# A change to a kernel

A Trainium2 kernel in raw Bass. Each change is traced through the code before it is run; then its result is given, and at the end why.

## The inputs

From the reference program:

~~~python
kernel_name = 'mk_gps_d2_gnn_r16_9a1049'
~~~

The reference program's inputs, by name, type and shape:

~~~text
x: float32 [3125, 256]
src: int32 [100000]
dst: int32 [100000]
edge_attr_128: float32 [100000, 128]
edge_type_8: int32 [100000]
node_type_4: int32 [3125]
L0_gnn_Wn: float32 [256, 256]
L0_gnn_bn: float32 [256]
L0_gnn_We: float32 [256, 128]
L0_gnn_be: float32 [256]
L0_gnn_attn: float32 [1, 1, 256]
L0_mix_w_qkv: float32 [768, 256, 5]
L0_mix_bn_gamma: float32 [768]
L0_mix_bn_beta: float32 [768]
L0_mix_w_dw: float32 [768, 1, 5]
L0_mix_w_pw: float32 [768, 32, 1]
L0_mix_w_res: float32 [256, 512, 1]
L0_mix_b_res: float32 [256]
L0_ffn_gate_w: float32 [256, 16]
L0_ffn_gate_b: float32 [16]
L0_ffn_w1: float32 [16, 256, 512]
L0_ffn_b1: float32 [16, 512]
L0_ffn_w2: float32 [16, 512, 256]
L0_ffn_b2: float32 [16, 256]
L0_ffn_gamma: float32 [256]
L0_ffn_beta: float32 [256]
L1_gnn_k_linears: float32 [4, 256, 256]
L1_gnn_q_linears: float32 [4, 256, 256]
L1_gnn_v_linears: float32 [4, 256, 256]
L1_gnn_a_linears: float32 [4, 256, 256]
L1_gnn_relation_att: float32 [8, 4, 64, 64]
L1_gnn_relation_msg: float32 [8, 4, 64, 64]
L1_gnn_relation_pri: float32 [8, 4]
L1_gnn_skip: float32 [4]
L1_mix_w_norm1: float32 [256]
L1_mix_w_qkv: float32 [256, 768]
L1_mix_w_out: float32 [256, 256]
L1_mix_b_out: float32 [256]
L1_mix_w_norm2: float32 [256]
L1_ffn_Wg: float32 [256, 8]
L1_ffn_bg: float32 [8]
L1_ffn_W1: float32 [8, 256, 512]
L1_ffn_b1: float32 [8, 512]
L1_ffn_W2: float32 [8, 512, 256]
L1_ffn_b2: float32 [8, 256]
~~~

## The kernel

This version passes the check below. Parts that the changes do not touch are left out, as marked.

~~~python
from contextlib import ExitStack
import math
import numpy as np
import concourse.bass as bass
from concourse import mybir
F32 = mybir.dt.float32
I32 = mybir.dt.int32
U32 = mybir.dt.uint32
BF16 = mybir.dt.bfloat16
ALU = mybir.AluOpType
ACT = mybir.ActivationFunctionType
X_AX = mybir.AxisListType.X
N = 3125
P = 125
NT = 25
D = 256
E = 100000
C = 784
EP = 128 * C
QC = C // 4
NTI = EP // 512
NS = NTI + NT - 1
WROW = 2052
MS = (2 * N + 16 * 127) // 128 * 128
NTS = (N + 4 * 127) // 128
RW = 260
BIG = 1.0e30
PADN = 4000
MX = float(np.float32(0.99999))
T0 = float(0.5 * math.log((1.0 + MX) / (1.0 - MX)))
BLK = [(500 * b, min(500, N - 500 * b)) for b in range(7)]
class Eng:
    def __init__(self, engine, sem):
        self.engine, self.sem, self.n, self.seen = engine, sem, 0, {}
    def wait(self, *tokens):
        for t in tokens:
            if t is None:
                continue
            if isinstance(t, list):
                self.wait(*t)
                continue
            s, v = t
            if self.seen.get(id(s), 0) < v:
                self.seen[id(s)] = v
                self.engine.wait_ge(s, v)
    def op(self, fn, *tokens):
        self.wait(*tokens)
        self.n += 1
        fn(self.engine).then_inc(self.sem, 1)
        return (self.sem, self.n)
    def chain(self, fns, *tokens):
        t = None
        for k, fn in enumerate(fns):
            t = self.op(fn, t) if k else self.op(fn, *tokens)
        return t
    def do(self, fn, *tokens):
        self.wait(*tokens)
        fn(self.engine)
    @property
    def now(self):
        return (self.sem, self.n)
class Chan:
    def __init__(self, sem):
        self.sem, self.n = sem, 0
    def dma(self, eng, out, in_, *tokens):
        eng.wait(*tokens)
        self.n += 16
        eng.engine.dma_start(out, in_).then_inc(self.sem, 16)
        return (self.sem, self.n)
    def dma125(self, eng, out, in_, *tokens):
        self.dma(eng, out[0:112], in_[0:112], *tokens)
        return self.dma(eng, out[112:P], in_[112:P])
    @property
    def now(self):
        return (self.sem, self.n)
class Ring:
    def __init__(self, bufs):
        self.bufs, self.free, self.k = bufs, [None] * len(bufs), 0
    def take(self):
        i = self.k % len(self.bufs)
        self.k += 1
        return i, self.bufs[i], self.free[i]
def build(nc, I, out):
    ctx = ExitStack()
    with ctx:
        nsem = [0]
        def sem():
            nsem[0] += 1
            return ctx.enter_context(nc.semaphore(f"s{nsem[0]}"))
        V, A, T, G, S = (Eng(e, sem()) for e in (nc.vector, nc.scalar, nc.tensor, nc.gpsimd, nc.sync))
        ENG = [V, A, T, G, S]
        chans = []
        def chan():
            chans.append(Chan(sem()))
            return chans[-1]
        def barrier():
            every = [e.now for e in ENG if e.n] + [c.now for c in chans if c.n]
            for e in ENG:
                e.wait(every)
        WIDE = 52800
        mem = ctx.enter_context(nc.sbuf_tensor("mem", [128, WIDE], F32))
        bank = [ctx.enter_context(nc.psum_tensor(f"bank{i}", [128, 512], F32)) for i in range(8)]
        class Arena:
            def __init__(self, at):
                self.at = at
            def get(self, *dims, parts=128, dt=None):
                n = int(np.prod(dims))
                v = mem[0:parts, self.at:self.at + n]
                self.at += n
                assert self.at <= WIDE, self.at
                if dt is not None:
                    v = v.bitcast(dt)
                if len(dims) == 2:
                    v = v.rearrange("p (a b) -> p a b", b=dims[1])
                if len(dims) == 3:
                    v = v.rearrange("p (a b c) -> p a b c", b=dims[1], c=dims[2])
                return v
        def dram(name, shape, dt=F32):
            return nc.dram_tensor(name, shape, dt).ap()
# ... lines 120 to 131 left out
        ys_d = dram("ys_d", [2 * N + MS, D])
        rie_d = dram("rie_d", [MS, 1], I32)
        def bc(ap, axis, n):
            v = ap.unsqueeze(axis)
            shape = list(v.shape)
            shape[axis] = n
            return v.to_broadcast(shape)
        def rowb(ap, off, n, parts=128):
            return bass.AP(ap.tensor, off, [[0, parts], [1, n]])
# ... lines 141 to 147 left out
        JV = top.get(NS)
        REG = top.get(3, NS, dt=I32)
        SAME = top.get(NS)
# ... lines 151 to 157 left out
        XAT = top.at
        X = top.get(NT, D, parts=P)
# ... lines 160 to 162 left out
        BASE = top.at
# ... lines 164 to 166 left out
        GRP = [range(g, g + 5) for g in range(0, NT, 5)]
# ... lines 168 to 172 left out
        t_ones = V.op(lambda e: e.memset(ones, 1.0))
        def ln_begin(g, src, eps, *tokens):
            a, b = g[0], g[-1] + 1
            for t in g:
                V.op(lambda e: e.bn_stats(st[:, t, :], src[:, t, :]), *tokens)
            for t in g:
                tk = V.op(lambda e: e.bn_aggr(mv[:, t, :], st[:, t, :]), V.now)
            tk = V.op(lambda e: e.tensor_scalar(rstd[:, a:b], mv[:, a:b, 1], eps, None, ALU.add), tk)
            return A.op(lambda e: e.activation(rstd[:, a:b], rstd[:, a:b], ACT.Sqrt), tk)
        def ln_end(g, dst, src, tok):
            a, b = g[0], g[-1] + 1
            tk = V.op(lambda e: e.reciprocal(rstd[:, a:b], rstd[:, a:b]), tok)
            tk = V.op(lambda e: e.scalar_tensor_tensor(mv[:, a:b, 0], mv[:, a:b, 0], -1.0, rstd[:, a:b], ALU.mult, ALU.mult), tk)
            return [A.op(lambda e: e.activation(dst[:, t, :], src[:, t, :], ACT.Identity, bias=mv[:, t, 0:1],
                                                scale=rstd[:, t:t + 1]), tk) for t in g]
        def ln_pipe(dst, src, eps, before):
            done, late = [], None
            for g in GRP:
                for t in g:
                    tk = before(t)
                now = (g, ln_begin(g, src, eps, tk))
                if late:
                    done += ln_end(late[0], dst, src, late[1])
                late = now
            return done + ln_end(late[0], dst, src, late[1])
        s2 = Arena(BASE)
        TT = s2.get(6, N)
        HQAT = s2.at
        HQ = s2.get(2, N)
# ... lines 202 to 253 left out
        def norm(t):
            ix, xn, fx = rx.take()
            xns[t] = (ix, xn, V.op(lambda e: e.tensor_scalar(xn, X[:, t, :], mv[:, t, 0:1], rstd[:, t:t + 1],
                                                             ALU.subtract, ALU.mult), trs, fx))
        def turn(t):
            ix, xn, t1 = xns.pop(t)
            ib, b, fb = rb.take()
            T.wait(c_in.now, fb, t1)
            for k in range(2):
                tp = T.op(lambda e: e.transpose(b[:, k * P:(k + 1) * P], xn[:, 128 * k:128 * k + 128], ident[0:P, 0:P]))
            rx.free[ix] = tp
            it, xt, ft = rt.take()
            rb.free[ib] = t3 = A.op(lambda e: e.activation(xt, b[:, 0:2 * P].rearrange("p (k n) -> p k n", k=2), ACT.Copy),
                                    tp, ft)
            xts[t] = (it, xt, t3)
# ... lines 269 to 284 left out
        GJ = s1t.get(NT - 1)
        GI = s1t.get(NT - 1, dt=I32)
# ... lines 287 to 289 left out
        TJ = s1t.get(NS)
# ... lines 291 to 295 left out
        def begun(j):
            return V.op(lambda e: e.tensor_scalar(under, dstF, float(P * j), None, ALU.is_lt, ALU.add,
                                                  accum_out=cnt[:, j - 1:j]), t_dst, V.now)
# ... lines 299 to 338 left out
        def slow(fns, *tokens):
            for k, fn in enumerate(fns):
                tk = V.op(fn, *(tokens if k == 0 else (V.now,)))
                if k % 4 == 3:
                    yield
            return tk
# ... lines 345 to 392 left out
        def pass1():
# ... lines 394 to 397 left out
            late = []
            def scores(k, i, g, tg):
                rg.free[i] = [rg.free[i], G.op(lambda e: e.tensor_copy(Pt[:, 4 * k:4 * k + 4], g[:, :, D + 1]), tg)]
            for k in range(QC):
                i, g, fg = rg.take()
                G.wait(fg)
                for c in range(4):
                    cg[i].n += 16
# ... lines 406 to 422 left out
            def load(k):
                i, b, fb = re.take()
                bf = b.rearrange("p a f -> p (a f)")
                def src(p0, n):
                    return bass.AP(ea.tensor, (C * p0 + 8 * k) * 128, [[C * 128, n], [1, 1024]])
                if k < full:
                    ce[i].dma(A, bf, src(0, 128), fb, tz)
                else:
                    ce[i].dma(A, bf[0:112], src(0, 112), fb, tz)
                    ce[i].dma(A, bf[112:127], src(112, 15))
                got[k] = (i, b, ce[i].now)
# ... lines 434 to 442 left out
        def mixer0():
# ... lines 444 to 457 left out
            FX = X
# ... lines 459 to 501 left out
            def ball(t):
                ih, h0, fh = rh.take()
                hs[t] = (ih, h0, A.op(lambda e: e.activation(h0, X[:, t, :], ACT.Identity, bias=nmr[:, t:t + 1],
                                                             scale=fac[:, t:t + 1]), tk, fh))
# ... lines 506 to 521 left out
            for _ in prep:
                pass
            T.wait(tHQ)
            tn = [None] * 6
            for oc in range(6):
# ... lines 527 to 559 left out
            rf = Ring([bank[4], bank[5]])
            def squares(ps, src, k, last, tok, mine):
                i, sq, f = rsq.take()
                n = src.shape[-1]
                ta = A.op(lambda e: e.activation(sq[:, 0:n], src, ACT.Square), f, tok)
                rsq.free[i] = mine[0] = T.op(lambda e: e.matmul(ps[:, 0:n], ones, sq[:, 0:n], start=k == 0, stop=k == last), ta)
                return ta
            def factor(ps, nb, n, mine, free):
                a = A.op(lambda e: e.activation(nb[0][:, 0:n], ps[:, 0:n], ACT.Sqrt), mine, free)
                t = V.chain([
                    lambda e: e.tensor_scalar(nb[0][:, 0:n], nb[0][:, 0:n], 1e-15, None, ALU.max),
                    lambda e: e.reciprocal(nb[1][:, 0:n], nb[0][:, 0:n]),
                    lambda e: e.scalar_tensor_tensor(nb[1][:, 0:n], nb[0][:, 0:n], T0, nb[1][:, 0:n], ALU.min, ALU.mult),
                ], a)
                return a, t
            def blocks(which, SB, RD, nb, psn):
                fnorm = fnb = fO = None
                mine = [None]
                for b in which:
                    l0, n = BLK[b]
                    tb = TT[:, :, l0:l0 + n]
                    T.wait(fnorm)
                    for oc in range(6):
                        ta = A.op(lambda e: e.activation(tb[:, oc, :], tb[:, oc, :], ACT.Relu, bias=bbi[:, oc:oc + 1],
# ... lines 584 to 589 left out
                    tT = V.op(lambda e: e.tensor_tensor(tb, tb, bc(nb[1][:, 0:n], 1, 6), ALU.mult), t)
                    T.wait(fnorm)
                    for oc in range(6):
                        i, ps, f = rb.take()
                        tm = T.op(lambda e: e.matmul(ps[:, 0:n], Wd[:, oc, :], tb[:, oc, :], start=True, stop=True), f, tT, twd)
                        if oc < 4:
                            tv = V.op(lambda e: e.tensor_scalar(SB[:, oc, 0:n], ps[:, 0:n], 0.0, None, ALU.max), tm, tconv, fO)
                        else:
                            tv = V.op(lambda e: e.tensor_copy(SB[:, oc, 0:n], ps[:, 0:n]), tm, tconv, fO)
                        squares(psn, tb[:, oc, :], 2 * oc, 11, tT, mine)
# ... lines 600 to 619 left out
                    for q in range(4):
                        i, ps, f = rb.take()
                        kk = tb[:, 2 + q, :] if q < 2 else SB[:, q, 0:n]
                        tm = T.op(lambda e: e.matmul(ps[:, 0:n], blk, kk, start=True, stop=True), f, c_in.now, tv if q == 0 else None)
                        tv = rb.free[i] = V.op(lambda e: e.tensor_tensor(vs[q], vs[q], ps[:, 0:n], ALU.mult), tm, t)
                        ta = A.op(lambda e: e.activation(RD[:, q, 0:n], vs[q], ACT.Square), tv)
                        yield
                    for m0 in range(0, n, P):
                        tile = (l0 + m0) // P
                        i, ps, f = rf.take()
                        T.wait(f, ta, tv, c_m.now)
                        for q in range(4):
                            T.op(lambda e: e.matmul(ps[0:P, 0:D], vs[q][:, m0:m0 + P], wres[:, q, :], start=q == 0, stop=q == 3))
# ... lines 633 to 643 left out
            while pair:
                for g in list(pair) if ahead <= 0 else pair[:1]:
                    if next(g, pair) is pair:
                        pair.remove(g)
# ... lines 648 to 650 left out
            XL = mem[0:P, BASE:BASE + NT * D].rearrange("p (t d) -> p t d", d=D)
            tx = c_x.dma125(A, XL, I["x"].rearrange("(t p) d -> p t d", p=P), A.now, V.now, T.now)
            a = A.op(lambda e: e.activation(ss3, ss3, ACT.Sqrt), tv2)
            t = V.chain([
                lambda e: e.tensor_scalar(ss3, ss3, 1e-15, None, ALU.max),
                lambda e: e.reciprocal(f3, ss3),
                lambda e: e.scalar_tensor_tensor(f3, ss3, T0, f3, ALU.min, ALU.mult),
# ... lines 658 to 664 left out
            a = A.op(lambda e: e.activation(ss4, ss4, ACT.Sqrt), a)
            t = V.op(lambda e: e.tensor_scalar(n4, ss4, 1e-15, None, ALU.max), a)
            a = A.op(lambda e: e.activation(f4, n4, ACT.Tanh), t)
            t = V.chain([
# ... lines 669 to 675 left out
        def run(*gens):
            parts = [[g, n, 0] for g, n in gens]
            while parts:
                p = min(parts, key=lambda p: p[2] / p[1])
                cost = next(p[0], p)
                if cost is p:
                    parts.remove(p)
                else:
                    p[2] += cost or 1
        run((pass1(), 196), (edge_logits(), 98), (mixer0(), 290))
        barrier()
        def softmax(z, ex, dst, ar, heads, tok):
# ... lines 688 to 703 left out
            tt1 = T.op(lambda e: e.transpose(cat[0:1, 128:256], dst[:, C - 1:C], ident))
            fd, ld, df, db, ca, cb, wk = (row[0:1, i, :] for i in range(7))
            wide = lambda i: row[0:1, i, :]
            t = V.chain([
                lambda e: e.tensor_copy(fd, cat[0:1, 0:128]),
                lambda e: e.tensor_copy(ld, cat[0:1, 128:256]),
                lambda e: e.tensor_tensor(wk, fd, ld, ALU.not_equal),
                lambda e: e.tensor_tensor(ca[:, 1:128], fd[:, 1:128], ld[:, 0:127], ALU.not_equal),
                lambda e: e.memset(ca[:, 0:1], 1.0),
                lambda e: e.tensor_copy(cb[:, 0:127], ca[:, 1:128]),
                lambda e: e.memset(cb[:, 127:128], 1.0),
                lambda e: e.tensor_tensor(df, wk, ca, ALU.add),
                lambda e: e.tensor_tensor(db, wk, cb, ALU.add),
                lambda e: e.tensor_scalar(df, df, -BIG, None, ALU.mult),
                lambda e: e.tensor_scalar(db, db, -BIG, None, ALU.mult),
# ... lines 719 to 722 left out
            for h in range(heads):
                zh, eh = z(h), ex(h)
                t1 = V.op(lambda e, zh=zh: e.tensor_tensor_scan(fw, pf, zh, 0.0, ALU.add, ALU.max), t, tpb, tlast)
                t2 = V.op(lambda e, zh=zh: e.tensor_tensor_scan(bw[:, ::-1], pb[:, ::-1], zh[:, ::-1], 0.0, ALU.add,
                                                                ALU.max))
                T.op(lambda e: e.transpose(cat[0:1, 0:128], fw[:, C - 1:C], ident), t1, t)
                tp = T.op(lambda e: e.transpose(cat[0:1, 128:256], bw[:, 0:1], ident), t2)
                sf, sb_ = wide(6), wide(7)
                tv = V.chain([
                    lambda e: e.tensor_tensor_scan(sf, df, cat[0:1, 0:128], 0.0, ALU.add, ALU.max),
                    lambda e: e.tensor_tensor_scan(sb_[:, ::-1], db[:, ::-1], cat[0:1, 128:256][:, ::-1], 0.0, ALU.add,
                                                   ALU.max),
                    lambda e: e.tensor_tensor(fd[:, 1:128], sf[:, 0:127], ca[:, 1:128], ALU.add),
                    lambda e: e.memset(fd[:, 0:1], -BIG),
# ... lines 737 to 741 left out
                tv = V.chain([
                    lambda e: e.tensor_copy(cols, bank[1][:, 0:2]),
                    lambda e: e.tensor_tensor(fw, fw, bw, ALU.max),
                    lambda e: e.tensor_scalar(uu, dst, dst[:, 0:1], -BIG, ALU.not_equal, ALU.mult),
                    lambda e: e.scalar_tensor_tensor(fw, uu, cols[:, 0:1], fw, ALU.add, ALU.max),
                    lambda e: e.tensor_scalar(uu, dst, dst[:, C - 1:C], -BIG, ALU.not_equal, ALU.mult),
                    lambda e: e.scalar_tensor_tensor(fw, uu, cols[:, 1:2], fw, ALU.add, ALU.max),
                    lambda e, zh=zh: e.tensor_tensor(fw, zh, fw, ALU.subtract),
                ], tm)
                tlast = A.op(lambda e, eh=eh: e.activation(eh, fw, ACT.Exp), tv)
            return tlast
        s3 = Arena(BASE + NT * D)
        zero = s3.get(D)
        chan().dma(A, xs_d.rearrange("(s p) d -> p s d", p=128), bc(zero, 1, MS // 128),
# ... lines 756 to 759 left out
        t = V.chain([
            lambda e: e.tensor_tensor(zz, Pt, tt, ALU.add),
            lambda e: e.tensor_scalar(zz, zz, wB[:, 128:129], None, ALU.add),
            lambda e: e.tensor_scalar(aa, zz, 0.01, None, ALU.mult),
            lambda e: e.tensor_tensor(aa, aa, zz, ALU.max),
            lambda e: e.tensor_copy(rec0[:, :, 0], dstF),
        ])
# ... lines 767 to 771 left out
        rid_v = rid_d.rearrange("(p s) a -> p (s a)", p=128)
        G.wait(c_rid.dma(A, rid_v, rid))
        for t in range(NT):
            c_rids.n += 16
# ... lines 776 to 779 left out
        def steps(acc, rows, rec, width, nrec, make, ar, tz, by_step):
# ... lines 781 to 789 left out
            q_v = rec.rearrange("(t p i) f -> t p (i f)", p=128, i=4)
            last = tz
            LAG = 2
            pend = {}
            def add(g):
                ps, w, tm, ip = pend.pop(g)
                reg = V.engine.value_load(REG[0:1, 0, g:g + 1], min_val=0, max_val=NT - 1)
                a = acc[:, bass.ds(reg, 1), 0:w].rearrange("p a c -> p (a c)")
                rp.free[ip] = V.op(lambda e: e.tensor_tensor(a, a, ps[0:P, 0:w], ALU.add), tm, last)
                return rp.free[ip]
            for g in range(NS):
                i, rb_, fr = rr.take()
                _, qb_, _ = rq.take()
                S.wait(fr)
                cr[i].n += 32
                def load(e, g=g, rb_=rb_, qb_=qb_, s=cr[i].sem):
                    t = e.value_load(REG[0:1, 1, g:g + 1], min_val=0, max_val=NTI - 1)
                    src = r_v[g] if by_step else r_v[bass.ds(t, 1), :, :].rearrange("a p c -> (a p) c")
                    e.dma_start(rb_.rearrange("p i d -> p (i d)"), src).then_inc(s, 16)
                    e.dma_start(qb_.rearrange("p i f -> p (i f)"),
                                q_v[bass.ds(t, 1), :, :].rearrange("a p c -> (a p) c")).then_inc(s, 16)
                S.do(load)
                tin = cr[i].now
                im, M, fm = rm.take()
                _, dd, _ = rdl.take()
                td = V.op(lambda e, g=g, dd=dd, qb_=qb_: e.tensor_scalar(dd, qb_[:, :, 0], JV[:, g:g + 1], None,
                                                                            ALU.subtract), tin, fm)
                lhs, rhs, tv = make(M, dd, rb_, qb_, td, tin)
                ip, ps, fp = rp.take()
                T.wait(tv, tin, fp)
                for k in range(4):
                    tm = T.op(lambda e, k=k, ps=ps, lhs=lhs, rhs=rhs: e.matmul(ps[0:P, 0:rhs(k).shape[-1]], lhs[:, k, :],
                                                                               rhs(k), start=k == 0, stop=k == 3))
                rm.free[im] = tm
                rr.free[i] = tm
                pend[g] = (ps, rhs(0).shape[-1], tm, ip)
                if g >= LAG:
                    last = add(g - LAG)
            for g in range(NS - LAG, NS):
                last = add(g)
            return last
        s3 = Arena(BASE)
        Y = s3.get(NT, D, parts=P)
        acc0 = s3.get(NT, RW, parts=P)
        tz = V.op(lambda e: e.memset(acc0, 0.0))
        def make0(M, dd, rb_, qb_, td, tin):
            for k in range(4):
                tv = V.op(lambda e, k=k: e.tensor_scalar(M[:, k, :], iota[:, 0:P], dd[:, k:k + 1], qb_[:, k, 1:2],
                                                         ALU.is_equal, ALU.mult), td)
            return M, (lambda k: rb_[:, k, 0:D + 1]), tv
        last = steps(acc0, hs_d, rec0_d, RW, 2, make0, s3, tz, False)
        den = s3.get(NT, parts=P)
        t = V.chain([
            lambda e: e.tensor_scalar(den, acc0[:, :, D], 1e-16, None, ALU.add),
            lambda e: e.reciprocal(den, den),
        ], last)
        def join(m):
            t1 = V.op(lambda e: e.tensor_scalar(acc0[:, m, 0:D], acc0[:, m, 0:D], den[:, m:m + 1], 0.0, ALU.mult, ALU.max), t)
            return V.op(lambda e: e.tensor_tensor(X[:, m, :], X[:, m, :], acc0[:, m, 0:D], ALU.add), t1)
        ty = ln_pipe(Y, X, 1e-5, join)
        def experts(ar, NE, y, ty, base, wall, b2, gw, gb, func, weighted, finish, between=None):
            nsl = (2 * N + NE * 127) // 128
            acc = ar.get(NT, D, parts=P)
            wb_ = [ar.get(WROW) for _ in range(4)]
            xb = [ar.get(2, D) for _ in range(4)]
            xTb = [ar.get(2, 128) for _ in range(2)]
            hTb = [ar.get(4, 128) for _ in range(2)]
            yb = [ar.get(D) for _ in range(16)]
            ride = ar.get(nsl, dt=I32)
            spare = ar.get(nsl)
            sr = ar.get(2, NT, parts=P)
            hf = ar.get(2, NT, parts=P)
            srI = ar.get(2, NT, parts=P, dt=I32)
            gb_ = [ar.get(2, D, parts=P) for _ in range(4)]
            yTb = [ar.get(2, P) for _ in range(3)]
            b2r = ar.get(D)
            gwc = ar.get(2, NE)
            gbB = ar.get(NE)
            lg = ar.get(NT, NE, parts=P)
            gate = ar.get(NT, NE, parts=P)
            oh1 = ar.get(NT, NE, parts=P)
            oh2 = ar.get(NT, NE, parts=P)
            cm = ar.get(NT, NE, parts=P)
            mx = ar.get(NT, 8, parts=P)
            mi = ar.get(NT, 8, parts=P, dt=U32)
            mf = ar.get(NT, 8, parts=P)
            wa = ar.get(NT, parts=P)
            wb = ar.get(NT, parts=P)
            sl = ar.get(2, NT, parts=P)
            slI = ar.get(2, NT, parts=P, dt=I32)
            esI = ar.get(nsl, parts=P, dt=I32)
            gTb = [ar.get(P) for _ in range(3)]
            cs = chan()
            cs.dma(A, b2r[0:NE, :], b2)
            cs.dma(A, gwc, gw.rearrange("(k p) n -> p k n", p=128))
            cs.dma(A, gbB, rowb(gb, 0, NE))
            tk = V.op(lambda e: e.tensor_scalar(spare, ones[:, 0:nsl], pid, float(nsl), ALU.mult, ALU.mult))
            tk = V.op(lambda e: e.tensor_tensor(spare, spare, iota[:, 0:nsl], ALU.add), tk)
            tk = V.op(lambda e: e.tensor_scalar(ride, spare, float(2 * N), None, ALU.add), tk)
            rie_v = rie_d[0:128 * nsl, :].rearrange("(p s) a -> p (s a)", p=128)
            cri, cris = chan(), chan()
            tri_ = cri.dma(A, rie_v, ride, tk)
            rt = Ring(bank[0:2])
            ry = Ring(yTb)
            yTs = {}
            def turn_y(t):
                i, b, f = rt.take()
                for k in range(2):
                    tp = T.op(lambda e: e.transpose(b[:, k * P:(k + 1) * P], y[:, t, 128 * k:128 * k + 128],
                                                    ident[0:P, 0:P]), f, ty[t])
                iy, yT, fy = ry.take()
                rt.free[i] = ta = A.op(lambda e: e.activation(
                    yT, b[:, 0:2 * P].rearrange("p (k n) -> p k n", k=2), ACT.Copy), tp, fy)
                yTs[t] = (iy, yT, ta)
            turn_y(0)
            for t in range(NT):
                if t + 1 < NT:
                    turn_y(t + 1)
                iy, yT, ta = yTs.pop(t)
                for k in range(2):
                    tm = T.op(lambda e: e.matmul(bank[2][0:P, NE * t:NE * t + NE], yT[:, k, :], gwc[:, k, :],
# ... lines 911 to 914 left out
            for t in range(NT):
                tk1 = V.op(lambda e, t=t: e.max(mx[:, t, :], lg[:, t, :]), tk)
            for t in range(NT):
                tk1 = V.op(lambda e, t=t: e.max_index(mi[:, t, :], mx[:, t, :], lg[:, t, :]), tk1)
# ... lines 919 to 940 left out
            csc = chan()
            G.wait(tl, ty)
            for t in range(NT):
                for k in range(2):
# ... lines 945 to 948 left out
            tsc = csc.now
            G.wait(tsr, tri_)
            for t in range(NT):
                for k in range(2):
                    cris.n += 16
                    G.do(lambda e: e.indirect_dma_start(
                        out=rie_d[0:128 * nsl, :], out_offset=bass.IndirectOffsetOnAxis(ap=srI[:, k, t:t + 1], axis=0),
                        in_=nid[:, k, t:t + 1], in_offset=None).then_inc(cris.sem, 16))
            tg = tl
            if weighted:
                tk = V.op(lambda e: e.tensor_tensor(wb, mx[:, :, 1], mx[:, :, 0], ALU.subtract), tl)
                tk = A.op(lambda e: e.activation(wb, wb, ACT.Exp), tk)
                tg = V.chain([
                    lambda e: e.tensor_scalar(wa, wb, 1.0, None, ALU.add),
                    lambda e: e.reciprocal(wa, wa),
                    lambda e: e.tensor_tensor(wb, wb, wa, ALU.mult),
                    lambda e: e.tensor_tensor(oh1, oh1, bc(wa, 2, NE), ALU.mult),
                    lambda e: e.tensor_tensor(oh2, oh2, bc(wb, 2, NE), ALU.mult),
                ], tk)
            tg = V.op(lambda e: e.tensor_tensor(gate, oh1, oh2, ALU.add), tg)
            rg2 = Ring(bank[5:8])
            rgt = Ring(gTb)
            gts = {}
            def turn_g(t):
                i, b, f = rg2.take()
                ig, gt, fg = rgt.take()
                tp = T.op(lambda e: e.transpose(b[0:NE, 0:P], gate[:, t, :], ident[0:P, 0:P]), tg, f)
                rg2.free[i] = A.op(lambda e: e.activation(gt[0:NE, :], b[0:NE, 0:P], ACT.Copy), tp, fg)
                gts[t] = (ig, gt, rg2.free[i])
            turn_g(0)
            for t in range(NT):
                if t + 1 < NT:
                    turn_g(t + 1)
                ig, gt, ta = gts.pop(t)
                i, b, f = rg2.take()
                rgt.free[ig] = tm = T.op(lambda e: e.matmul(b[0:P, 0:D], gt[0:NE, :], b2r[0:NE, :], start=True, stop=True),
                                         ta, f, cs.now)
                rg2.free[i] = tacc = V.op(lambda e: e.tensor_tensor(acc[:, t, :], b[0:P, 0:D], base[:, t, :], ALU.add), tm, ty)
            rw, rx, rxT, rh, ryb = Ring(wb_), Ring(xb), Ring(xTb), Ring(hTb), Ring(yb)
            cw = [chan() for _ in wb_]
# ... lines 989 to 994 left out
            xs_v = xs_d[0:128 * nsl, :].rearrange("(s p) d -> p s d", p=128)
            S.wait(ts)
            xt, wt, got, done = {}, {}, {}, {}
            def fetch(s):
                i, w, f = rw.take()
                S.wait(f)
                reg = S.engine.value_load(esI[0:1, s:s + 1], min_val=0, max_val=NE - 1)
                wt[s] = (i, w, cw[i].dma(S, w, wall[bass.ds(reg, 1), :, :].rearrange("a p c -> (a p) c")))
            def rows(s):
                i, x_, f = rx.take()
                n = min(2, nsl - s)
                got[s] = got[s + 1] = (i, x_, cx[i].dma(S, x_[:, 0:n, :], xs_v[:, s:s + n, :], f, tsc))
            def turn(s):
                i, x_, tin = got.pop(s)
                ib, b, f = rbt.take()
                for k in range(2):
                    tp = T.op(lambda e: e.transpose(b[:, 128 * k:128 * k + 128], x_[:, s % 2, 128 * k:128 * k + 128], ident),
                              tin, f)
                rx.free[i] = tp
                it, x_T, ft = rxT.take()
                rbt.free[ib] = tv = V.op(lambda e: e.tensor_copy(x_T, b[:, 0:256].rearrange("p (k n) -> p k n", k=2)), tp, ft)
                xt[s] = (it, x_T, tv)
            def first(s):
                it, x_T, tv = xt.pop(s)
                iw, w, tw = wt[s]
                ib, b, f = rb1.take()
# ... lines 1021 to 1030 left out
                return ih, h, ta
            def second(s, ih, h, ta):
                iw, w, tw = wt.pop(s)
                ib, b, f = rb2.take()
                for c in range(4):
                    tm = T.op(lambda e: e.matmul(b[:, 0:D], h[:, c, :], w[:, 1024 + D * c:1024 + D * c + D], start=c == 0,
                                                 stop=c == 3), ta, f)
                rh.free[ih] = rw.free[iw] = tm
                iy, o, fy = ryb.take()
                rb2.free[ib] = tv = V.op(lambda e: e.tensor_copy(o, b[:, 0:D]), tm, fy)
                done[s] = (iy, o, tv)
            def store(s):
                iy, o, tv = done.pop(s)
                G.wait(tv, trd)
                cy[iy].n += 16
                G.do(lambda e: e.indirect_dma_start(
                    out=ys_d, out_offset=bass.IndirectOffsetOnAxis(ap=ride[:, s:s + 1], axis=0),
                    in_=o, in_offset=None).then_inc(cy[iy].sem, 16))
                ryb.free[iy] = cy[iy].now
            for s in range(3):
                fetch(s)
            rows(0)
            rows(2)
            turn(0)
            late = None
            for s in range(nsl):
                if s == 13:
                    trd = cri.dma(S, ride, rie_v, cris.now)
                    for k in range(s - 2):
                        store(k)
                if s >= 13:
                    store(s - 2)
                if s % 2 == 0 and s + 4 < nsl:
                    rows(s + 4)
                if s + 1 < nsl:
                    turn(s + 1)
                now = first(s)
                if late:
                    second(s - 1, *late)
                if s + 3 < nsl:
                    fetch(s + 3)
                late = now
            second(nsl - 1, *late)
            store(nsl - 2)
            store(nsl - 1)
            if between:
                between()
            rg = Ring(gb_)
            cg = [chan() for _ in gb_]
            ys_v = ys_d[0:2 * N, :].rearrange("(k t p) d -> t p k d", k=2, p=P)
            S.wait(ryb.free)
            for t in range(NT):
                i, g, f = rg.take()
                cg[i].dma125(S, g, ys_v[t], f)
                tv = tacc
                for k, wk in ((0, wa), (1, wb)):
                    if weighted:
                        tv = V.op(lambda e: e.scalar_tensor_tensor(acc[:, t, :], g[:, k, :], wk[:, t:t + 1], acc[:, t, :],
                                                                   ALU.mult, ALU.add), cg[i].now, tv, tg)
                    else:
                        tv = V.op(lambda e: e.tensor_tensor(acc[:, t, :], acc[:, t, :], g[:, k, :], ALU.add), cg[i].now, tv)
                rg.free[i] = tv
                if t % 5 == 4:
                    finish(t // 5, acc, tv)
        barrier()
        f0 = Arena(BASE + NT * D)
        gam = f0.get(D)
        bet = f0.get(D)
        c_f = chan()
        c_f.dma(A, gam, rowb(I["f0_gamma"], 0, D))
        c_f.dma(A, bet, rowb(I["f0_beta"], 0, D))
        high = Arena(WIDE - 4160)
        RA = [high.get(2, 1024) for _ in range(2)]
        priB = high.get(32)
        c_l = chan()
        tz = [G.op(lambda e, m=m: e.memset(RA[m], 0.0)) for m in range(2)][-1]
        for m, name in enumerate(("att", "msg")):
            for h in range(4):
                hc, i = h // 2, h % 2
                c_l.dma(S, RA[m][64 * i:64 * i + 64, hc, :].rearrange("p (r o) -> p r o", r=8)[:, :, 64 * i:64 * i + 64],
                        I[name][h], tz)
        c_l.dma(S, priB, rowb(I["pri"], 0, 32))
        LWAT = BASE + NT * D + C + NT * 3 * D // 2
        LW = [mem[:, LWAT + 2048 * k:LWAT + 2048 * k + 2048].rearrange("p (k n) -> p k n", k=2) for k in range(3)]
        def early_weights():
            for m, name in enumerate(("k_lin", "q_lin", "v_lin")):
                for kc in range(2):
                    c_l.dma(S, LW[m][:, kc, :].rearrange("p (t n) -> p t n", t=4),
                            I[name][:, 128 * kc:128 * kc + 128, :].rearrange("t p n -> p t n"), T.now, A.now)
        first, second = {}, {}
        tyl = []
        def out0(k, acc):
            g, a, b = GRP[k], GRP[k][0], GRP[k][-1] + 1
            tk = V.op(lambda e: e.reciprocal(rstd[:, a:b], rstd[:, a:b]), first.pop(k))
            for t in g:
                t1 = V.op(lambda e: e.scalar_tensor_tensor(acc[:, t, :], acc[:, t, :], mv[:, t, 0:1], gam[0:P, :],
                                                           ALU.subtract, ALU.mult), tk, c_f.now)
                t1 = V.op(lambda e: e.scalar_tensor_tensor(acc[:, t, :], acc[:, t, :], rstd[:, t:t + 1], bet[0:P, :],
                                                           ALU.mult, ALU.add), t1)
                t1 = V.op(lambda e: e.tensor_tensor(X[:, t, :], X[:, t, :], acc[:, t, :], ALU.add), t1)
            second[k] = ln_begin(g, X, 1e-5, t1)
        def finish0(k, acc, tok):
            first[k] = ln_begin(GRP[k], acc, 1e-5, tok)
            if k >= 1:
                out0(k - 1, acc)
            if k >= 2:
                tyl.extend(ln_end(GRP[k - 2], Y, X, second.pop(k - 2)))
            if k == len(GRP) - 1:
                out0(k, acc)
                tyl.extend(ln_end(GRP[k - 1], Y, X, second.pop(k - 1)))
                tyl.extend(ln_end(GRP[k], Y, X, second.pop(k)))
        experts(f0, 16, Y, ty, Y, I["f0_w"], I["f0_b2"], I["f0_gw"], I["f0_gb"], ACT.Relu, True, finish0,
                early_weights)
        assert f0.at <= WIDE - 4160
        csc = chan()
        for t in range(NT):
            csc.n += 16
            G.wait(tyl[t])
            G.do(lambda e: e.indirect_dma_start(
                out=xs_d, out_offset=bass.IndirectOffsetOnAxis(ap=tslI[:, t:t + 1], axis=0),
                in_=Y[:, t, :], in_offset=None).then_inc(csc.sem, 16))
        tsc = csc.now
        barrier()
        g1 = Arena(BASE)
        XN = g1.get(NT, D, parts=P)
        dstF = g1.get(C)
        Q3 = g1.get(NT * 3 * D // 2, parts=P, dt=BF16).rearrange("p (t s d) -> p t s d", s=3, d=D)
        g1_own = g1.at
        s5 = Arena(LWAT + 3 * 2048)
        assert g1.at == LWAT
        etI = s5.get(C, dt=I32)
        kvI = etI
        dst2 = [s5.get(C // 2, dt=BF16) for _ in range(2)]
        rest = [s5.get(D) for _ in range(2)]
        KVo = [s5.get(8, 512) for _ in range(2)]
        early = Arena(s5.at - 4096)
        srcI = early.get(C, dt=I32)
        dstI = early.get(C, dt=I32)
        f1_, f2_ = early.get(C), early.get(C)
        c_5 = chan()
        c_5.dma(S, srcI, I["src"])
        c_5.dma(S, dstI, I["dst"])
        c_5.dma(S, etI, I["etype"])
        tk = V.op(lambda e: e.tensor_scalar(priB, priB, 0.125, None, ALU.mult), c_l.now)
        for hc in range(2):
            tk = V.op(lambda e, hc=hc: e.tensor_tensor(
                RA[0][:, hc, :].rearrange("p (r i d) -> p r i d", r=8, i=2),
                RA[0][:, hc, :].rearrange("p (r i d) -> p r i d", r=8, i=2),
                bc(priB.rearrange("p (r h i) -> p r h i", r=8, h=2)[:, :, hc, :], 3, 64), ALU.mult), tk)
        tra = tk
        V.chain([
            lambda e: e.tensor_copy(dstF, dstI),
            lambda e: e.tensor_copy(f1_, srcI),
            lambda e: e.tensor_copy(f2_, etI),
            lambda e: e.scalar_tensor_tensor(f2_, f1_, 8.0, f2_, ALU.mult, ALU.add),
            lambda e: e.tensor_copy(kvI, f2_),
# ... lines 1187 to 1213 left out
        def rows(s):
            i, x_, f = rxb.take()
            n = min(2, NTS - s)
            got[s] = got[s + 1] = (i, x_, cx[i].dma(S, x_[:, 0:n, :], xs_v[:, s:s + n, :], f, tsc))
        def turn(s):
            nonlocal ft
            i, x_, tin = got.pop(s)
            for k in range(2):
                tp = T.op(lambda e: e.transpose(bank[0][:, 128 * k:128 * k + 128], x_[:, s % 2, 128 * k:128 * k + 128], ident),
                          tin, ft)
            rxb.free[i] = tp
            ix, xt, fx = rx.take()
            ft = A.op(lambda e: e.activation(xt, bank[0][:, 0:256].rearrange("p (k n) -> p k n", k=2), ACT.Copy), tp, fx)
            xts[s] = (ix, xt, ft)
        def typed(s):
            nonlocal fkv, fq
            ix, xt, ta = xts.pop(s)
            tau = T.engine.value_load(tauI[0:1, s:s + 1], min_val=0, max_val=3)
            for m, ps, f in ((0, bank[1][:, 0:D], fkv), (2, bank[1][:, D:2 * D], fkv), (1, bank[2][:, 0:D], fq)):
# ... lines 1233 to 1246 left out
            t1 = rr.free[ir] = V.op(lambda e: e.tensor_tensor(o[:, 2, :], r_, o[:, 1, :], ALU.subtract), t1)
            G.wait(t1)
            c_q[iq].n += 16
            G.do(lambda e: e.indirect_dma_start(
# ... lines 1251 to 1253 left out
        def turn2(s):
            nonlocal fkt
            ik, kv, tkv = kvs.pop(s)
            for c in range(4):
                tp = T.op(lambda e: e.transpose(bank[3][:, 128 * c:128 * c + 128], kv[:, 128 * c:128 * c + 128], ident), tkv, fkt)
            rkv.free[ik] = tp
            it, kt, f = rk.take()
            fkt = A.op(lambda e: e.activation(kt, bank[3][:, :].rearrange("p (k n) -> p k n", k=4), ACT.Copy), tp, f)
            kts[s] = (it, kt, fkt)
        def relate(s):
            it, kt, ta = kts.pop(s)
            io, ko, fo = ro.take()
            tev = []
            for m in range(2):
                for hc in range(2):
                    for half in range(2):
# ... lines 1270 to 1274 left out
                        if half == 0:
                            te = A.op(lambda e: e.activation(dst_, src_, ACT.Copy), tm, fo)
                        else:
                            te = V.op(lambda e: e.tensor_copy(dst_, src_), tm, fo)
                        ro_ps.free[im] = te
                        tev.append(te)
            rk.free[it] = tm
            G.wait(tev)
            c_kv[io].n += 16
            G.do(lambda e: e.indirect_dma_start(
# ... lines 1285 to 1293 left out
        for s in range(NTS):
# ... lines 1295 to 1301 left out
            if s + 1 < NTS:
                turn2(s + 1)
        c_5.dma125(S, Q3, q3_d[0:N, :].rearrange("(t p) (s d) -> p t s d", p=P, s=3), rqo.free)
        barrier()
        s6 = Arena(g1_own)
        kvb = [s6.get(4, 512) for _ in range(4)]
        prod = [s6.get(1024)]
        red = [s6.get(16) for _ in range(2)]
        SCg = s6.get(NS, 16)
        JP = s6.get(NS)
# ... lines 1312 to 1315 left out
        def pass2():
            rk, rp, rr, ri, rd, rmt = Ring(kvb), Ring(prod), Ring(red), Ring(kib), Ring(drb), Ring(MTb)
            ci = [chan() for _ in kib]
            cg = [chan() for _ in kvb]
            cs = [chan() for _ in kvb]
            c_sc = chan()
# ... lines 1322 to 1332 left out
            def load(g):
                i, ki, f1 = ri.take()
                i2, dr, f2 = rd.take()
                S.wait(f1, f2)
                t = S.engine.value_load(REG[0:1, 1, g:g + 1], min_val=0, max_val=NTI - 1)
                ci[i].dma(S, ki, kvi_v[bass.ds(t, 1), :, :].rearrange("a p c -> (a p) c"))
                inp[g] = (i, ki, i2, dr, ci[i].dma(S, dr[0:2, :], dst_v[bass.ds(t, 1), :, :].rearrange("a k e -> (a k) e")))
            def spread(g):
                ii, ki, i2, dr, tin = inp[g]
                tbs[g] = rd.free[i2] = T.op(lambda e: e.matmul(bank[7][0:P, :], one2[0:2, 0:P], dr[0:2, :], start=True,
                                                               stop=True), tin, fbc, tjp)
            def expand(g):
                im, M, tM = mts.pop(g)
                j = T.engine.value_load(REG[0:1, 0, g:g + 1], min_val=0, max_val=NT - 1)
                q = [Q3[:, bass.ds(j, 1), x_, :].rearrange("p a d -> p (a d)") for x_ in range(3)]
# ... lines 1348 to 1357 left out
            def score(g):
                nonlocal tsc
                i, kv, tg = kvs.pop(g)
                rk.free[i] = [cs[i].dma(S, vs_v[g], kv[:, :, D:2 * D], tg)]
                ip, pr, fp = rp.take()
                for half, (ib, b, tm) in enumerate(exs.pop(g)):
                    rbq.free[ib] = tv = V.op(lambda e: e.tensor_tensor(
                        pr[:, 512 * half:512 * half + 512].rearrange("p (c d) -> p c d", c=2), kv[:, 2 * half:2 * half + 2, 0:D],
                        b.rearrange("p (c d) -> p c d", c=2), ALU.mult), tm, tg, fp)
                rk.free[i].append(tv)
                prv = pr.rearrange("p (c d) -> p c d", c=16)
                if g == 0:
                    rp.free[ip] = tsc = V.op(lambda e: e.tensor_reduce(SCg[:, 0, :], prv, X_AX, ALU.add), V.now)
                else:
                    ir, r, fr = rr.take()
                    rp.free[ip] = t1 = V.op(lambda e: e.tensor_reduce(r, prv, X_AX, ALU.add), V.now, fr)
# ... lines 1374 to 1376 left out
            def store(g):
                t = S.engine.value_load(REG[0:1, 2, g:g + 1], min_val=0, max_val=NTI + NT - 1)
                c_sc.dma(S, sc_v[bass.ds(t, 1), :, :].rearrange("a p c -> (a p) c"), SCg[:, g, :], scs.pop(g))
            for g in range(3):
                load(g)
            spread(0)
            for g in range(NS):
# ... lines 1384 to 1386 left out
                fbc = V.op(lambda e: e.tensor_scalar(M[0:P, :], bank[7][0:P, :], JP[0:P, g:g + 1], None, ALU.is_equal),
                           tbs.pop(g), fm, tjp)
                mts[g] = (im, M, fbc)
                if g + 1 < NS:
                    spread(g + 1)
                ii, ki, i2, dr, tin = inp.pop(g)
                i, kv, f = rk.take()
                G.wait(f, tin)
                for c in range(4):
                    cg[i].n += 16
                    G.do(lambda e: e.indirect_dma_start(
                        out=kv[:, c, :], out_offset=None, in_=kv_d[0:8 * N, :],
                        in_offset=bass.IndirectOffsetOnAxis(ap=ki[:, c:c + 1], axis=0)).then_inc(cg[i].sem, 16))
                ri.free[ii] = cg[i].now
                kvs[g] = (i, kv, cg[i].now)
                if g >= 2:
                    score(g - 2)
# ... lines 1404 to 1414 left out
        def mixer1():
# ... lines 1416 to 1421 left out
            HM = XN
# ... lines 1423 to 1441 left out
            def rms(src, tok):
                for t in range(NT):
                    a = A.op(lambda e, t=t: e.activation(jk, src[:, t, :], ACT.Square, accum_out=sso[:, t:t + 1]), tok, A.now)
                t_ = V.op(lambda e: e.tensor_scalar(r1, sso, 1.0 / D, 1e-6, ALU.mult, ALU.add), a)
                a = A.op(lambda e: e.activation(r1, r1, ACT.Sqrt), t_)
                return V.op(lambda e: e.reciprocal(r1, r1), a)
# ... lines 1448 to 1559 left out
        SC = s7.get(C, 4)
# ... lines 1561 to 1569 left out
        rvw = Ring(vw)
        def make1(M, dd, rb_, qb_, td, tin):
            i, w, f = rvw.take()
            t1 = V.op(lambda e: e.tensor_tensor(M, bc(iota[:, 0:P], 1, 4), bc(dd, 2, P), ALU.is_equal), td)
            t2 = A.op(lambda e: e.activation(w[:, :, D:RW], qb_[:, :, 1:5], ACT.Copy), tin, f)
            tv = [E_.op(lambda e: e.tensor_tensor(w[:, i0:i1, 0:D].rearrange("p i (h d) -> p i h d", h=4),
                                                  rb_[:, i0:i1, :].rearrange("p i (h d) -> p i h d", h=4),
                                                  bc(qb_[:, i0:i1, 1:5], 3, 64), ALU.mult), tin, f)
                  for E_, i0, i1 in ((G, 0, 3), (V, 3, 4))]
            rvw.free[i] = (T.sem, T.n + 4)
            return M, (lambda k: w[:, k, :]), [t1, t2, tv]
        last = steps(acc1, vs_d, rec1_d, D, 5, make1, s7, tz, True)
        den = s7.get(NT, 4, parts=P)
        AL = s7.get(2, 1024)
# ... lines 1584 to 1598 left out
        rg, rt = Ring(ag), Ring(agT)
        rb = Ring(bank[4:6])
        rm = Ring(bank[0:4])
        T.wait(last)
        ats = {}
        def pre(m):
            i, a_, f = rg.take()
            t1 = V.op(lambda e: e.tensor_tensor(
                a_.rearrange("p (h d) -> p h d", h=4), acc1[:, m, 0:D].rearrange("p (h d) -> p h d", h=4),
                bc(den[:, m, :], 2, 64), ALU.mult), t, f)
            return i, a_, t1
        def turn_a(m, i, a_, t1):
            ib, b, fb = rb.take()
            for k in range(2):
                tp = T.op(lambda e: e.transpose(b[:, k * P:(k + 1) * P], a_[:, 128 * k:128 * k + 128], ident[0:P, 0:P]),
                          t1, fb)
            rg.free[i] = tp
            it, at, ft = rt.take()
            ta = A.op(lambda e: e.activation(at, b[:, 0:2 * P].rearrange("p (k n) -> p k n", k=2), ACT.Copy), tp, ft)
            rb.free[ib] = ta
            ats[m] = (it, at, ta)
# ... lines 1620 to 1634 left out
        def both(m):
            nxt = pre(m + 2) if m + 2 < NT else None
            tv = post(m)
            if nxt:
                turn_a(m + 2, *nxt)
            return tv
        turn_a(0, *pre(0))
        turn_a(1, *pre(1))
        Y = mem[0:P, BASE:BASE + NT * D].rearrange("p (t d) -> p t d", d=D)
# ... lines 1644 to 1647 left out
        out_v = out.rearrange("(t p) d -> p t d", p=P)
        def finish1(k, acc, tok):
            a, b = GRP[k][0], GRP[k][-1] + 1
            c_o.dma125(S, out_v[:, a:b, :], acc[:, a:b, :], tok)
        experts(f1, 8, Y, ty, X, I["f1_w"], I["f1_b2"], I["f1_gw"], I["f1_gb"], ACT.Gelu, False, finish1)
        S.wait(c_o.now)
        barrier()
def kernel(**a):
    import concourse.bacc as bacc
    from concourse.bass_utils import run_bass_kernel_spmd
    def arr(v):
        return np.ascontiguousarray(np.asarray(v))
    a = {k: np.asarray(v) for k, v in a.items()}
    def edges(v, fill):
        w = np.full(EP, fill, v.dtype)
        w[:E] = v
        return w.reshape(128, C)
    def experts(w1, b1, w2):
        n = len(w1)
        return np.concatenate([w1.reshape(n, 2, 128, 512).transpose(0, 2, 1, 3).reshape(n, 128, 1024),
                               w2.reshape(n, 4, 128, D).transpose(0, 2, 1, 3).reshape(n, 128, 1024),
                               b1.reshape(n, 4, 128).transpose(0, 2, 1)], 2)
    perm = np.array([96 * (b % 8) + 32 * (b // 8) + i for b in range(24) for i in range(32)])
    p = np.arange(128)
    feeds = {
# ... lines 1673 to 1677 left out
        "c_iota": np.tile(np.arange(128, dtype=np.float32), (128, 1)),
        "c_blk": (p[:, None] // 32 == p[None, :] // 32).astype(np.float32),
        "c_hm4": (p[:, None] // 32 == np.arange(4)[None, :]).astype(np.float32),
        "c_steps": np.tile(np.arange(NS, dtype=np.float32), (128, 1)),
# ... lines 1682 to 1702 left out
    for name, v in feeds.items():
        v = arr(v)
        arrays["in_" + name] = v
        ins[name] = nc.dram_tensor("in_" + name, v.shape, mybir.dt.from_np(v.dtype), kind="ExternalInput").ap()
    out = nc.dram_tensor("out_0", (N, D), F32, kind="ExternalOutput").ap()
# ... lines 1708 to 1711 left out
~~~

## The check

Each version is built for the chip and then run in the instruction-level simulator with its race detector on. The run must end, and the outputs must be finite and agree with the reference within bounds. A version can fail by a data race, a semaphore race, a deadlock, NaN or inf, wrong values, a read of memory that it has not written, or a refusal by the build. The simulator fills memory that was never written with NaN and refuses most reads of bytes that still belong to an earlier tile. The race detector takes semaphore waits and drains, with what follows from them, as order. Queue order serves between TensorE's matmuls and transposes, except in the row-tile case below; on another engine it does not order a compute instruction's write after an earlier compute instruction's read, whatever the distance. It also counts as data races, when nothing orders them, two engines on one PSUM bank and 32-partition quadrant, reads included; two matmuls from different row tiles of one tiling mode into one bank and quadrant; and two Pool instructions in which different Q7 cores both read or both write the same 16 partitions, the cores being counted from each operand's start partition. A wait on an engine's compute instruction covers its earlier compute instructions. Most reads of SBUF or PSUM bytes last written under another tensor's name are refused, padding included.

## Change 1, to the kernel above

~~~diff
--- before.py
+++ after.py
@@ -851,6 +851,7 @@
             nsl = (2 * N + NE * 127) // 128
             acc = ar.get(NT, D, parts=P)
             wb_ = [ar.get(WROW) for _ in range(4)]
+            xat = ar.at
             xb = [ar.get(2, D) for _ in range(4)]
             xTb = [ar.get(2, 128) for _ in range(2)]
             hTb = [ar.get(4, 128) for _ in range(2)]
@@ -860,7 +861,9 @@
             sr = ar.get(2, NT, parts=P)
             hf = ar.get(2, NT, parts=P)
             srI = ar.get(2, NT, parts=P, dt=I32)
-            gb_ = [ar.get(2, D, parts=P) for _ in range(4)]
+            assert ar.at - xat >= 3 * 10 * D
+            late_ = Arena(xat)
+            gb_ = [late_.get(2, 5 * D, parts=P) for _ in range(3)]
             yTb = [ar.get(2, P) for _ in range(3)]
             b2r = ar.get(D)
             gwc = ar.get(2, NE)
@@ -1077,21 +1080,25 @@
                 between()
             rg = Ring(gb_)
             cg = [chan() for _ in gb_]
-            ys_v = ys_d[0:2 * N, :].rearrange("(k t p) d -> t p k d", k=2, p=P)
+            ys_v = ys_d[0:2 * N, :].rearrange("(k t p) d -> p k t d", k=2, p=P)
             S.wait(ryb.free)
-            for t in range(NT):
-                i, g, f = rg.take()
-                cg[i].dma125(S, g, ys_v[t], f)
-                tv = tacc
-                for k, wk in ((0, wa), (1, wb)):
+            for k, g in enumerate(GRP):
+                i, y_, f = rg.take()
+                y_ = y_.rearrange("p k (t d) -> p k t d", d=D)
+                S.wait(f)
+                for c in range(2):
+                    tin = cg[i].dma125(S, y_[:, c], ys_v[:, c, g[0]:g[-1] + 1, :])
+                for t in g:
+                    a, y0, y1 = acc[:, t, :], y_[:, 0, t - g[0], :], y_[:, 1, t - g[0], :]
                     if weighted:
-                        tv = V.op(lambda e: e.scalar_tensor_tensor(acc[:, t, :], g[:, k, :], wk[:, t:t + 1], acc[:, t, :],
-                                                                   ALU.mult, ALU.add), cg[i].now, tv, tg)
+                        tv = G.op(lambda e: e.tensor_scalar(y0, y0, wa[:, t:t + 1], None, ALU.mult), tin, tg)
+                        tv = G.op(lambda e: e.tensor_tensor(a, a, y0, ALU.add), tv, tacc)
+                        tv = V.op(lambda e: e.scalar_tensor_tensor(a, y1, wb[:, t:t + 1], a, ALU.mult, ALU.add), tv, tin, tg)
                     else:
-                        tv = V.op(lambda e: e.tensor_tensor(acc[:, t, :], acc[:, t, :], g[:, k, :], ALU.add), cg[i].now, tv)
+                        tv = G.op(lambda e: e.tensor_tensor(a, a, y0, ALU.add), tin, tacc)
+                        tv = V.op(lambda e: e.tensor_tensor(a, a, y1, ALU.add), tin, tv)
                 rg.free[i] = tv
-                if t % 5 == 4:
-                    finish(t // 5, acc, tv)
+                finish(k, acc, tv)
         barrier()
         f0 = Arena(BASE + NT * D)
         gam = f0.get(D)
@@ -1117,7 +1124,7 @@
                 for kc in range(2):
                     c_l.dma(S, LW[m][:, kc, :].rearrange("p (t n) -> p t n", t=4),
                             I[name][:, 128 * kc:128 * kc + 128, :].rearrange("t p n -> p t n"), T.now, A.now)
-        first, second = {}, {}
+        first, second, summed = {}, {}, {}
         tyl = []
         def out0(k, acc):
             g, a, b = GRP[k], GRP[k][0], GRP[k][-1] + 1
@@ -1127,18 +1134,17 @@
                                                            ALU.subtract, ALU.mult), tk, c_f.now)
                 t1 = V.op(lambda e: e.scalar_tensor_tensor(acc[:, t, :], acc[:, t, :], rstd[:, t:t + 1], bet[0:P, :],
                                                            ALU.mult, ALU.add), t1)
-                t1 = V.op(lambda e: e.tensor_tensor(X[:, t, :], X[:, t, :], acc[:, t, :], ALU.add), t1)
-            second[k] = ln_begin(g, X, 1e-5, t1)
+                summed[k] = G.op(lambda e: e.tensor_tensor(X[:, t, :], X[:, t, :], acc[:, t, :], ALU.add), t1)
         def finish0(k, acc, tok):
+            last = len(GRP) - 1
             first[k] = ln_begin(GRP[k], acc, 1e-5, tok)
-            if k >= 1:
-                out0(k - 1, acc)
-            if k >= 2:
-                tyl.extend(ln_end(GRP[k - 2], Y, X, second.pop(k - 2)))
-            if k == len(GRP) - 1:
-                out0(k, acc)
-                tyl.extend(ln_end(GRP[k - 1], Y, X, second.pop(k - 1)))
-                tyl.extend(ln_end(GRP[k], Y, X, second.pop(k)))
+            for n in range(k, k + 4 if k == last else k + 1):
+                if 0 <= n - 1 <= last:
+                    out0(n - 1, acc)
+                if 0 <= n - 2 <= last:
+                    second[n - 2] = ln_begin(GRP[n - 2], X, 1e-5, summed.pop(n - 2))
+                if 0 <= n - 3 <= last:
+                    tyl.extend(ln_end(GRP[n - 3], Y, X, second.pop(n - 3)))
         experts(f0, 16, Y, ty, Y, I["f0_w"], I["f0_b2"], I["f0_gw"], I["f0_gb"], ACT.Relu, True, finish0,
                 early_weights)
         assert f0.at <= WIDE - 4160
~~~

### Trace

1. The hunks, in order.
- `xat = ar.at` records the arena offset right after `wb_`, before `xb`.
- `gb_` was four buffers of 2×256 words from `ar`, after `srI`. It becomes three of 2×1280 words from `Arena(xat)`, laid over what starts at `xb`; an assert guards the size.
- The final sum goes by groups of five tiles: `ys_v` is permuted, each group takes two `dma125` calls on `cg[i]`, the k=0 products and sums move to G, and `finish(k, acc, tv)` is called per group.
- `first, second` gains `summed`.
- `out0` moves the add into X from V to G and no longer calls `ln_begin`.
- `finish0` becomes a three-stage pipeline over n.

2. What does `gb_` lie on? The words from `xat` are `xb` 4×512 = 2048, `xTb` 2×256 = 512, `hTb` 2×512 = 1024 and `yb` 16×256 = 4096. They total 7680, and 3·10·256 = 7680, so `gb_` ends where `ride` begins. The assert holds, since `ride`, `spare`, `sr`, `hf` and `srI` add more. `ride`, `spare` and `srI` are untouched. The arena shrinks by 2048 words, so space is no concern.

3. Are the old users of those words finished before the first gather? `S.wait(ryb.free)` waits for the latest store of each of the 16 `yb` slots (nsl = 8282//128 = 64 for NE=16, 7266//128 = 56 for NE=8). The last store is issued after `G.wait(tv, trd)`, where tv is the V copy after the last `second` matmul. That T token covers all earlier T instructions: the reads of `xb` by the transposes, of `xTb` by `first`, and of `hTb` by `second`. The V copies into `xTb` and the A writes of `hTb` precede the matmuls that wait on them. The loads into `xb` were waited for by `turn`. The reuse inside `experts` is therefore ordered by `S.wait(ryb.free)`.

4. Does anything outside `experts` use words in that range? In the first call `between` is `early_weights`, issued just before the gathers. It writes LW, whose address is fixed: `LWAT = BASE + NT * D + C + NT * 3 * D // 2` = BASE + 6400 + 784 + 9600 = BASE+16784. The three LW buffers of 2048 words are [16784,18832), [18832,20880) and [20880,22928), relative to BASE.

5. Where is `xat` on that scale? `f0 = Arena(BASE + NT * D)` starts at 6400. `gam` and `bet` bring it to 6912, `acc` (6400) to 13312, and `wb_` (4·2052 = 8208) to 21520. So `xat` = BASE+21520. `gb_[0]` is [21520,24080), `gb_[1]` is [24080,26640), `gb_[2]` is [26640,29200). `gb_[0]` and LW[2] share [21520,22928), 1408 words on partitions 0 to 124. Before the change `gb_` lay past 29200, clear of LW; only the dead `wb_` and `xb` lay under it.

6. Is the overlap ordered? The v_lin loads are `c_l.dma(S, LW[m][:, kc, :]..., T.now, A.now)`. For m=2, kc=0 writes [20880,21904) and kc=1 writes [21904,22928). They increment the `c_l` semaphore. The next S waits are `S.wait(ryb.free)` (cy semaphores) and `S.wait(f)` with f = None for the first use. Neither names `c_l`. Then `dma125(S, y_[:, c], ...)` for group 0 writes [21520,22800) for c=0 and [22800,24080) for c=1. Both sets go out on S, but the Trainium skill's DMA page says two DMAs through the same engine are not ordered, and only the full completion semaphore orders them. Two writes to the same SBUF words are unordered.

7. Could another wait on `c_l` intervene? The printed wait on `c_l.now` is the V op scaling `priB`, after the whole of `experts` and the barrier. The G op `tensor_scalar(y0, y0, wa...)` waits on tin from `cg` and tg only, so its accesses race with the weight load as well. Group 3 takes `gb_[0]` again after `S.wait(f)`, a V token that does not carry `c_l` either.

8. What about the values? Even if the weight load landed first, the gathered rows and the G multiplies would leave LW[2] holding expert rows, so v_lin would be wrong in the typed projections. If it landed last, the expert sums would be wrong. This is a further consequence of the same fault.

9. The gathers otherwise: `y_[:, c]` is [125, 5, 256] and `ys_v[:, c, a:b, :]` the same. Each group adds 4×16 = 64 to its `cg`; tin is the last value of all four, so it is a full count. With GRP of five and three slots, slots 0,1,2,0,1 are used, and the reuse wait is the last V op, which waited on that tile's G add. Closed.

10. G operands: `y0`, `wa[:, t:t + 1]`, `a` are all SBUF, so Pool has no PSUM operand. The dependent G ops wait on tv. `tacc` is the last V base add and covers the earlier tiles. V's final add waits on G. Closed.

11. `finish0`: k=0 runs only `first`. k=1 runs `out0(0)`. k=2 runs `out0(1)` and `second[0]`. k=3 runs `out0(2)`, `second[1]` and `ln_end` 0. k=4 runs n=4 to 7, ending with `ln_end` 4. `ln_begin` of group n-2 on X waits on `summed`, G's last add, which covers its earlier ones. It rewrites mv of that group after `out0` read it; the G add was reached only through the final V token t1, and bn_stats waits on G, so the reads are covered. All `tyl` entries are made. In the second call `finish1` writes acc out, and no `between` is given, so no LW conflict arises.

12. Forecast: the pipeline and the overlay on `xb` to `yb` are ordered, but `gb_[0]` overlaps LW[2] by 1408 words, with no wait between the v_lin DMA and the group 0 gather. That missing order holds on every schedule and is met before the wrong v_lin values reach an output. The failure should be a data race in SBUF.

Verdict before the run: it fails with a data race (chance of passing: 3 in 100).

### Result

The version failed with a data race.

~~~text
RaceCondition: Single-core race (core 0)
WRITE(mem) without proper synchronization with prior op WRITE(mem) that updates s41 to 224, but this WRITE only waited on s41 >= 144. Both are SDMA packets (numbered per (queue, engine) ring, over the whole run, in the order their producers registered them): prior is packets on HWDGE queue of SP (qSPDynamicHW) engines 0,1,2,3,4,5,6,7,8,9,10,11,12,13,14,15 (#818 on engine 0); current is packets on HWDGE queue of SP (qSPDynamicHW) engines 0,1,2,3,4,5,6,7,8,9,10,11,12,13,14,15 (#820 on engine 0): the two DMAs spray these bytes over their engines differently (or the simulator does not know which e [cut]
Prior Instruction I-23147 :  SP DMACopy out=[dt.float32@mem_set+29506:[[52800, 128], [256, 4], [1, 256]]] in=[dt.float32@in_v_lin_set:[[256, 128], [65536, 4], [1, 256]]] queue=qSPDynamicHW mode=Copy oob_is_err=True cce_op=AluOpType.bypass single_packet=False ant_dge_precooked=True  update:S[s41]+=16
Current Instruction I-23165 :  SP DMACopy wait:S[s69]>=64 out=[dt.float32@mem_set+30146:[[52800, 112], [256, 5], [1, 256]]] in=[dt.float32@ys_d_set:[[256, 112], [32000, 5], [1, 256]]] queue=qSPDynamicHW mode=Copy oob_is_err=True cce_op=AluOpType.bypass single_packet=False ant_dge_precooked=True  update:S[s70]+=16
~~~

## Trying a fix

Step 6 of the trace found this fault. The prior write at mem 29506 is v_lin's kc=0 load into LW[2], fifth of six on s41: 144 + 5·16 = 224. The current one, at 30146, is group 0's gather into `gb_[0]`; its queue knows only s41 >= 144. Starting the overlay above LW keeps `early_weights` early.

~~~diff
--- before.py
+++ after.py
@@ -1146,4 +1146,5 @@
                 if 0 <= n - 3 <= last:
                     tyl.extend(ln_end(GRP[n - 3], Y, X, second.pop(n - 3)))
+        f0.at = max(f0.at, LWAT + 3 * 2048 - NT * D - 4 * WROW)
         experts(f0, 16, Y, ty, Y, I["f0_w"], I["f0_b2"], I["f0_gw"], I["f0_gb"], ACT.Relu, True, finish0,
                 early_weights)
~~~

The arena moves from BASE+6912 to BASE+8320, so `acc` ends at 14720, below LW at 16784, and `wb_` ends at 22928, exactly where LW[2] ends and `gb_` now begins. The shift costs 1408 words of the 2048 that the change saved, so the assert on `f0.at` should hold. The second `experts` call is untouched. The remaining risk is another fault hidden behind this race, in the Pool adds or in `finish0`, whose waits look complete. Chance of passing: 88 in 100.

The patched version passed the check.

The run confirms that with `f0.at` raised to BASE+8320 the race is gone; the patched version was not run on a chip. This cures the fault, since `gb_` and LW[2] no longer share bytes, and no wait is added. All three gather buffers, the Pool sums and the early weight loads stay. The price is 1408 of the 2048 words saved. The new start counts only `acc` and `wb_`, so a size changed there must be changed here too; a bound on `xat` inside `experts` is the other place to mend.

## Why change 1 failed

The rule is that of the Trainium skill's DMA page, which step 6 applies: a shared issuing queue does not order two DMAs that write the same bytes; a wait on the first one's full completion count before the second is issued does.

Before the change these lines were protected by place. `gb_` had words of its own beyond LW, and what lay under LW was dead: `early_weights` waits on `T.now` and `A.now`, and nothing later in `experts` wrote there. A chip would be harmed: even in issue order, gathered rows overwrite weights needed later (not run there).

The trace in hindsight. The forecast was right, and by the right cause. Steps 5 and 6 decided it: the address sum for `xat` against LWAT, then the absence of `c_l` from the waits before the group 0 gather. Both hold.

Step 7 goes too far in two places: its G op does not race with the weight load, and the V token before group 3 does carry that load's completion. Both rest on `tin`, the full count of group 0's gathers. The 112-partition ones run on all 16 engines, as the v_lin loads do, and were issued after them. Each engine's increment lands only after that engine's earlier writes. This comes too late for the group 0 gather itself, so the race stands.

The recount agrees on 7680, 21520, 22928, 1408, nsl 64 and 56, and 64 per group. The failing run confirms the unordered pair and the layout of step 5. Step 8's corrupted weights follow from the code but no run shows them, and the use of LW[2] in the typed projections rests partly on left-out lines of `typed`. The patched version keeps the three buffers, the new G sums and the three-stage `finish0`, so the closures of steps 9 to 11 agree with the check.

To carry over. When buffers are moved onto dead arena space, compute their range against every view cut at a fixed address too, such as LW from LWAT, and look for a completion wait on any DMA into it that may be in flight; a shared issuing queue gives none.
